# A change to a kernel

A Trainium2 kernel in raw Bass. Each change is traced through the code before it is run; then its result is given, and at the end why.

## The inputs

From the reference program:

~~~python
kernel_name = 'mk_gps_d2_gnn_r8_e9a270'
~~~

The reference program's inputs, by name, type and shape:

~~~text
x: float32 [1250, 512]
src: int32 [21250]
dst: int32 [21250]
L0_gnn_Wl1: float32 [512, 512]
L0_gnn_bl1: float32 [512]
L0_gnn_Wr1: float32 [512, 512]
L0_gnn_Wl2: float32 [512, 512]
L0_gnn_bl2: float32 [512]
L0_gnn_Wr2: float32 [512, 512]
L0_mix_Wq: float32 [512, 512]
L0_mix_Wk: float32 [512, 512]
L0_mix_Wv: float32 [512, 512]
L0_mix_W1: float32 [512, 512]
L0_mix_W2: float32 [512, 512]
L0_ffn_Wg: float32 [512, 8]
L0_ffn_bg: float32 [8]
L0_ffn_W1: float32 [8, 512, 256]
L0_ffn_b1: float32 [8, 256]
L0_ffn_W2: float32 [8, 256, 512]
L0_ffn_b2: float32 [8, 512]
L1_gnn_W1: float32 [512, 1024]
L1_gnn_b1: float32 [1024]
L1_gnn_W2: float32 [1024, 512]
L1_gnn_b2: float32 [512]
L1_mix_W_qk: float32 [1024, 512]
L1_ffn_ln_g: float32 [512]
L1_ffn_ln_b: float32 [512]
L1_ffn_Wq: float32 [512, 512]
L1_ffn_Wk: float32 [512, 512]
L1_ffn_Wv: float32 [512, 512]
L1_ffn_Wo: float32 [512, 512]
L1_ffn_qn_g: float32 [64]
L1_ffn_kn_g: float32 [64]
L1_ffn_gate_W: float32 [512, 8]
L1_ffn_gate_b: float32 [8]
L1_ffn_W1: float32 [8, 512, 256]
L1_ffn_b1: float32 [8, 256]
L1_ffn_W2: float32 [8, 256, 512]
L1_ffn_b2: float32 [8, 512]
~~~

## The kernel

This version passes the check below. Parts that the changes do not touch are left out, as marked.

~~~python
from contextlib import ExitStack
import concourse.bass as bass
from concourse import mybir
F32 = mybir.dt.float32
F32R = mybir.dt.float32r
BF16 = mybir.dt.bfloat16
F16 = mybir.dt.float16
I32 = mybir.dt.int32
ALU = mybir.AluOpType
ACT = mybir.ActivationFunctionType
AX_X = mybir.AxisListType.X
N = 1250
D = 512
TILE = 125
NT = N // TILE
FB = D // 128
# ... lines 17 to 21 left out
WIN = 128
LASTWIN = N - WIN
SETS, ST, SPAN = 34, 5, 48
LASTSPAN = N - SPAN
# ... lines 26 to 32 stand in the diff
def build(nc, x, src, dst, L0_gnn_Wl1, L0_gnn_bl1, L0_gnn_Wr1, L0_gnn_Wl2, L0_gnn_bl2, L0_gnn_Wr2,
          L0_mix_Wq, L0_mix_Wk, L0_mix_Wv, L0_mix_W1, L0_mix_W2,
          L0_ffn_Wg, L0_ffn_bg, L0_ffn_W1, L0_ffn_b1, L0_ffn_W2, L0_ffn_b2,
          L1_gnn_W1, L1_gnn_b1, L1_gnn_W2, L1_gnn_b2, L1_mix_W_qk,
# ... lines 37 to 40 left out
    with ctx:
        def at(name, shape, dt, offset):
            return nc.alloc_sbuf_tensor_at(name, shape, dt, offset=offset)
# ... lines 44 to 48 left out
        class Pair:
            def __init__(self, name, shape, offset, size=None, lo_at=None):
                size = lo_at - offset if lo_at else size or 4 * width(shape[1:])
                self.hi = at(name + "_hi", shape, F32R, offset)
                self.hi32 = AsF32(self.hi)
                self.lo = at(name + "_lo", shape, F32R, offset + size)
                self.lo32 = at(name + "_was", shape, F32, offset + size)
# ... lines 56 to 62 left out
        SLOT = 20480
        S = [A0 + 50016 + SLOT * k for k in range(6)]
# ... lines 65 to 68 left out
        ident = at("ident", [128, 128], F32, M0 + 5024)
# ... lines 70 to 78 left out
        ones2 = at("ones2", [128, 8], F32, m + 960)
        flags = at("flags", [1, 24], I32, m + 992)
        zero = at("zero", [128, 8], F32, m + 1088)
        xn = Pair("xn", [125, NT, D], S[0], SLOT)
        xnT = Pair("xnT", [128, FB, N], S[2], SLOT)
# ... lines 84 to 97 left out
        WB = Pair("WB", [128, FB, D], WB0)
# ... lines 99 to 149 left out
        X1 = at("X1", [125, NT, D], F32, S[5])
# ... lines 151 to 161 left out
        before = at("before", [125, E, E], F32, r0 + 1664)
# ... lines 163 to 166 left out
        owner = at("owner", [125, SLOTS, E - 1], F32, r0 + 2752)
# ... lines 168 to 170 left out
        xs = [at(f"xs{r}", [128, D], F32, S[3] + 9216 + 2048 * r) for r in range(NXS)]
# ... lines 172 to 176 left out
        slotM = at("slotM", [125, NT, SLOTS], F32, S[3] + 16576)
# ... lines 178 to 180 left out
        ids = at("ids", [125, NT], F32, S[3] + 20224)
        idxF = at("idxF", [128, SLOTS], F32, S[3] + 20288)
        idx = at("idx", [128, SLOTS], mybir.dt.uint32, S[3] + 20384)
        over16 = at("over16", [125, NT, SLOTS - 1], F32, S[3] + 14336)
# ... lines 185 to 198 stand in the diff
        bgB = [at(f"bgB{s}", [125, E], F32, GT_[s] + 4352) for s in range(2)]
        iota8 = at("iota8", [125, E], F32, GT_[0] + 4384)
        lgt = [at(f"lgt{s}", [125, NT, E], F32, GT_[s] + 4416) for s in range(2)]
        ex = [at(f"ex{s}", [125, NT, E], F32, GT_[s] + 4736) for s in range(2)]
        cand = at("cand", [125, NT, E], F32, GT_[0] + 5056)
        gred = [at(f"gred{s}", [125, 4, NT], F32, (S[3] + 20064, GT_[1] + 5376)[s]) for s in range(2)]
# ... lines 205 to 214 stand in the diff
        zT = Pair("zT", [128, FB, N], S[2], SLOT)
        h1T = Pair("h1T", [128, FB, N], S[1], lo_at=S[5])
        y3 = Pair("y3", [125, NT, D], S[4], lo_at=S[0])
        xg = [at(f"xg{r}", [125, D], F32, (S[1], S[1] + 2048, S[1] + 16384, S[1] + 18432)[r]) for r in range(WIDE)]
# ... lines 219 to 222 left out
        hxT = Pair("hxT", [128, FB, N], S[2], SLOT)
# ... lines 224 to 248 left out
        WT = {k: dram("WT_" + k, (D, D)) for k in torch_w}
        Xn = dram("x_rows", (N + 1, D))
        Ys = dram("y_slots", (SLOTS * 128, D))
# ... lines 252 to 255 left out
        def sem(name):
            return ctx.enter_context(nc.semaphore(name))
# ... lines 258 to 264 left out
        unit_in = [sem("unit_in0"), sem("unit_in1")]
        wr1_in = sem("wr1_in")
        unit_hi, unit_ready = sem("unit_hi"), sem("unit_ready")
        x_in = [sem(f"x_in{r}") for r in range(WIDE)]
        x_out = [sem(f"x_out{r}") for r in range(WIDE)]
        ln_var, ln_std, ln_xnf, ln_hi = sem("ln_var"), sem("ln_std"), sem("ln_xnf"), sem("ln_hi")
# ... lines 271 to 276 left out
        wt_out = [sem("wt_out0"), sem("wt_out1")]
# ... lines 278 to 281 left out
        pair_hi, pair_lo = sem("pair_hi"), sem("pair_lo")
# ... lines 283 to 294 left out
        w_hi = [sem(f"w{m + 1}_hi") for m in range(2)]
        w_ready = [sem(f"w{m + 1}_ready") for m in range(2)]
        bias_placed = sem("bias_placed")
        x2_sum, xn2_lo = sem("x2_sum"), sem("xn2_lo")
# ... lines 299 to 310 stand in the diff
        y3_hi, y3_ready = sem("y3_hi"), sem("y3_ready")
        x3_sum = sem("x3_sum")
        hx_hi, hx_ready = sem("hx_hi"), sem("hx_ready")
# ... lines 314 to 323 left out
        def plan(key, bank_):
            uses[bank_] += 1
            assert key not in place
            place[key] = (bank_, uses[bank_])
        ring_at = [0]
        def plan_ring(keys, ring=tuple(range(BANKS))):
            for key in keys:
                plan(key, ring[ring_at[0] % len(ring)])
                ring_at[0] += 1
# ... lines 333 to 363 left out
        ring_at[0] = 0
# ... lines 365 to 368 left out
        def still_made(eng, g):
            if g in BY_DVE:
                eng.wait_ge(still_by_dve, BY_DVE.index(g) + 1)
# ... lines 372 to 379 left out
        plan(("lg", 0), 7)
        ring_at[0] = 0
        for i in range(NT + 1):
            if i < NT:
                plan_ring([("a2", i)], (0, 1, 2, 3, 4, 5, 6))
            if i >= 1:
                plan_ring([("xt", 1, i - 1)], (0, 1, 2, 3, 4, 5, 6))
        ring_at[0] = 0
# ... lines 388 to 394 stand in the diff
        UNITS += [("Wqk1", 1), ("Wqk0", 0), ("gW1a", 1), ("gW2a", 0), ("gW1b", 1), ("gW2b", 0)]
        UNITS += [("aWv", 1), ("aWq", 0), ("aWk", 1)]
        WIDE_STAGES = ["xn", "xm0", "xa3", "xm1"]
        X_LOADS = ["x", "xmix", "xr2", "xq", "xa3", "xm1"]
        X_STORES = ["xmix", "xn", "xm0", "xq", "xa3", "xm1"]
        PARTS = [[i for i in range(NT) if i * WIDE // NT == r] for r in range(WIDE)]
        def plan_moe(s):
# ... lines 402 to 411 left out
            for b in range(BANKS):
                uses[b] += 4 * (PAIRS - 1)
            hd(7)
# ... lines 415 to 428 stand in the diff
            if g > 0:
                plan_ring([(k, i) for i in (2 * g - 2, 2 * g - 1) for k in ("dn", "mx")])
        plan_ring([("z", f, c) for f in range(FB) for c in range(3)])
# ... lines 432 to 434 left out
        for i in range(NT + 3):
            if i < NT:
                plan_ring([("a3", i)])
            if 2 <= i < NT + 2:
                plan_ring([("xt", 4, i - 2)])
# ... lines 440 to 497 left out
        ring_at[0] = 0
# ... lines 499 to 513 left out
        def bank(key):
            return PS[:, place[key][0], :]
        def completed(eng, key, later=0):
            b, n = place[key]
            eng.wait_ge(filled[b], later + n)
        def carried(eng, key, later=0):
            b, n = place[key]
            eng.wait_ge(drained[b], later + n)
        def drain(ins, key):
            ins.then_inc(drained[place[key][0]], 1)
        def natural(w):
            return w.rearrange("(b p) n -> p b n", p=128)
# ... lines 526 to 543 left out
        def x_stored(eng, key):
            r, n = out_no[key]
            eng.wait_ge(x_out[r], 16 * n)
        unit_no, landed = {}, [0, 0]
# ... lines 548 to 552 left out
        def unit_split(eng, name):
            eng.wait_ge(unit_ready, unit_no[name][2])
# ... lines 555 to 560 left out
        def _(sp):
# ... lines 562 to 566 left out
            sp.dma_start(rawk[:], natural(L0_mix_Wk)).then_inc(rawk_in, 16)
# ... lines 568 to 578 left out
            for i in range(2, NT):
                sp.wait_ge(ln_xnf, i - 1)
                load_x(("x", i), xin, i)
                if i == 2:
                    sp.dma_start(W1p.lo32[:], natural(L0_mix_W1)).then_inc(unit_in[0], 16)
                    sp.dma_start(raw2[:], natural(L0_mix_W2)).then_inc(raw2_in, 16)
                elif i == 3:
                    sp.dma_start(Wvp.lo32[:], natural(L0_mix_Wv)).then_inc(unit_in[1], 16)
                elif i == 4:
                    load_vectors()
                elif i == 5:
                    sp.dma_start(rawq[:], natural(L0_mix_Wq)).then_inc(rawq_in, 16)
            def load_raw(n):
                sp.dma_start(wraw[n % 2][:], natural(torch_w[names[n]])).then_inc(wraw_in[n % 2], 16)
            def store_transpose(n):
# ... lines 594 to 597 left out
                sp.dma_start(natural(WT[names[n]]), wout[n % 2][:]).then_inc(wt_out[n % 2], 16)
# ... lines 599 to 603 left out
            def load_unit(name, view):
                region = unit_no[name][0]
                sp.dma_start((WA, WB)[region].lo32[:], view).then_inc(unit_in[region], 16)
# ... lines 607 to 615 left out
            def load_transposed(name):
                n = names.index(name)
                sp.wait_ge(wt_out[n % 2], 16 * (n // 2 + 1))
                load_unit(name, natural(WT[name]))
# ... lines 620 to 622 left out
            for i in range(NT + 1):
# ... lines 624 to 632 left out
                if i >= 1:
# ... lines 634 to 640 left out
                    if i == NT - 1:
                        completed(sp, ("q", NT - 1))
                        sp.wait_ge(wt_out[1], 16)
                        sp.dma_start(WB.lo32[:], natural(WT["Wr1"])).then_inc(wr1_in, 16)
# ... lines 645 to 661 left out
            sp.dma_start(WgP[0].lo32[:], natural(L0_ffn_Wg)).then_inc(moe_in[0], 16)
# ... lines 663 to 680 left out
            for e in range(E):
                sp.dma_start(W2all[:, e, :, :], natural(L0_ffn_W2[e])).then_inc(moe_placed, 16)
            xnv = Xn[0:N, :].rearrange("(t p) d -> t p d", p=TILE)
            for i in range(NT):
                r, n = out_no[("xn", i)]
                sp.wait_ge(ln_xnf, lnno[(1, i)] + 1)
# ... lines 687 to 697 left out
            completed(sp, ("a2", NT - 1))
            for e in range(E):
                sp.dma_start(W1all[:, e, :, :], natural(L0_ffn_W1[e])).then_inc(moe_placed, 16)
# ... lines 701 to 716 stand in the diff
            for i in range(NT - WIDE, NT):
                x_stored(sp, ("xm0", i))
            for i in range(NT + 1):
                if i < NT:
                    if i >= 2:
                        x_stored(sp, ("xq", i - 2))
# ... lines 723 to 726 left out
                if i == NT - 1:
                    completed(sp, ("q2", NQ - 1, FB - 1))
                    load_unit("gW2a", natural(L1_gnn_W2[0:D, :]))
            completed(sp, ("h1", 0, FB - 1, 2))
            load_unit("gW1b", natural(L1_gnn_W1[:, D:2 * D]))
            completed(sp, ("yy", 0, NT - 1))
            load_unit("gW2b", natural(L1_gnn_W2[D:2 * D, :]))
            completed(sp, ("h1", 1, FB - 1, 2))
            load_unit("aWv", natural(L1_ffn_Wv))
# ... lines 736 to 738 left out
            stream("xa3", "xq", xev, xfv, xg, lambda i: sp.wait_ge(x3_sum, i + 1),
                   lambda i: sp.wait_ge(ln_xnf, lnno[(3, i)] + 1))
# ... lines 741 to 743 left out
            sp.dma_start(Wo.lo32[:], natural(L1_ffn_Wo)).then_inc(wo_in, 16)
# ... lines 745 to 749 left out
            sp.dma_start(WgP[1].lo32[:], natural(L1_ffn_gate_W)).then_inc(moe_in[1], 16)
# ... lines 751 to 766 left out
        def _(pool):
# ... lines 768 to 787 left out
            def split(name):
                region, landed_, _ = unit_no[name]
                pair = unit_pair(name)
                pool.wait_ge(unit_in[region], landed_)
                rounded(pair).then_inc(unit_hi, 1)
                pool.wait_ge(unit_hi, unit_no[name][2])
                pool.tensor_tensor(pair.lo[:], pair.lo32[:], pair.hi32[:], ALU.subtract).then_inc(unit_ready, 1)
# ... lines 795 to 819 left out
            def split_gate_weights(s):
                pool.wait_ge(moe_in[s], 48)
                for n, pair in enumerate((WgP[s], b2P[s])):
                    rounded(pair).then_inc(wg_hi, 1)
                    pool.wait_ge(wg_hi, n + 1)
                    pool.tensor_tensor(pair.lo[:], pair.lo32[:], pair.hi32[:], ALU.subtract).then_inc(wg_ready, 1)
            def split_experts(s):
                def part(e, e_, m):
# ... lines 828 to 832 left out
                    pool.tensor_tensor(pair.lo[:], pair.lo32[:], pair.hi32[:], ALU.subtract).then_inc(w_ready[m], 1)
# ... lines 834 to 857 left out
            for i in range(NT - WIDE, NT):
                x_stored(pool, ("xn", i))
            for n in range(SLOTS):
                if n >= NXS:
                    completed(pool, ("xA", n - NXS))
                pool.indirect_dma_start(out=xs[n % NXS][:], out_offset=None, in_=Xn[:],
                                        in_offset=bass.IndirectOffsetOnAxis(ap=idx[:, n:n + 1], axis=0))\
                    .then_inc(rows_in[n % NXS], 16)
            def x_plus_acc(s, i):
                carried(pool, ("eo", s, 6, i))
# ... lines 868 to 905 stand in the diff
                    .then_inc(xs_whole, 1)
            for name in ("gW1a", "gW2a", "gW1b", "gW2b", "aWv", "aWq", "aWk"):
                split(name)
# ... lines 909 to 980 left out
        def _(act):
            def hi(key, dst_, src_):
                completed(act, key)
                act_his.append(key)
                act.activation(dst_, src_, ACT.Copy).then_inc(hi_done, 1)
            def ln_sqrt(s, i):
                n = lnno[(s, i)]
                st = LNS[n % 2]
                act.wait_ge(ln_var, n + 1)
                act.activation(st[:, 9:10], st[:, 8:9], ACT.Sqrt).then_inc(ln_std, 1)
            def ln_T_hi(s, i, T):
                key = ("xt", s, i)
                hi(key, T.hi[:, :, i * TILE:(i + 1) * TILE],
                   bank(key)[:, 0:FB * TILE].rearrange("p (b n) -> p b n", b=FB))
            def work_hi(key):
# ... lines 996 to 998 left out
                elif key[0] == "mi":
                    b = key[1]
                    act.wait_ge(mi_sum, b + 1)
                    act.activation(MI.hi[:, b, :], MI.lo32[:, b, :], ACT.Copy).then_inc(mi_hi, 1)
# ... lines 1003 to 1005 left out
            for i in range(NT + 1):
                if i + 1 < NT:
                    ln_sqrt(0, i + 1)
                if i < NT:
                    act.wait_ge(ln_xnf, i + 1)
                    act.activation(xn.hi[:, i, :], xnf[i % 2][:], ACT.Copy).then_inc(ln_hi, 1)
# ... lines 1012 to 1015 left out
            def k_exp(b):
# ... lines 1017 to 1020 left out
                for c, (o, w) in enumerate(CH):
                    drain(act.activation(kT[b % 2][:, o:o + w], bank(("k", b, c))[:, 0:w], ACT.Exp,
# ... lines 1023 to 1026 left out
            def context_hi(b):
                carried(act, ("cx", b))
                act.activation(ctxp.hi[:, b, :], cxt[:], ACT.Copy).then_inc(cx_hi, 1)
            k_exp(0)
            for b in range(FB):
# ... lines 1032 to 1047 left out
                drain(act.activation(c1f[:], bank(("c1", b)), ACT.Copy), ("c1", b))
            c1_turned(FB - 1)
            def q_exp(i):
# ... lines 1051 to 1054 left out
                drain(act.activation(qe[i % 2][:], bank(("q", i))[0:TILE, :], ACT.Exp,
# ... lines 1056 to 1058 left out
            for i in range(NT):
                if i + 1 < NT:
                    q_exp(i + 1)
                for key in torch_after(i):
# ... lines 1063 to 1065 left out
                    if n >= 2 and ib == 0:
                        act.wait_ge(wt_out[n % 2], 16 * (n // 2))
                    drain(act.activation(wout[n % 2][:, ib, :], bank(key), ACT.Copy), key)
# ... lines 1069 to 1072 left out
            act.activation(AT[:, 0:4, :], zero[0:TILE, 0:1].broadcast_to((TILE, 4 * N))
                           .rearrange("p (j n) -> p j n", j=4), ACT.Copy).then_inc(at_zero, 1)
            act.wait_ge(wt_out[0], 16 * 3)
            act.wait_ge(wt_out[1], 16 * 3)
# ... lines 1077 to 1107 left out
            def pair_high():
                act.wait_ge(wr1_in, 16)
                act.activation(WB.hi[:], WB.lo32[:], ACT.Copy).then_inc(pair_hi, 1)
# ... lines 1111 to 1134 left out
            for f in range(FB):
                for c, (o, w) in enumerate(CH):
                    n += 1
                    act.wait_ge(a1_sum, n)
                    act.activation(hT.hi[:, f, o:o + w], hT.lo32[:, f, o:o + w], ACT.Relu).then_inc(a1_hi, 1)
# ... lines 1140 to 1153 left out
            def gate_exp(s):
                act.wait_ge(lg_less, s + 1)
                act.activation(ex[s][:], lgt[s][:], ACT.Exp).then_inc(lg_exp, 1)
            def acc_starts(s):
                for c, (o, w) in enumerate(CH):
                    hi(("gt", s, c), gT[s].hi[:, o:o + w], bank(("gt", s, c))[0:E, 0:w])
                for i in range(NT):
                    key = ("ac", s, i)
                    completed(act, key)
                    drain(act.activation(acc[:, i, :], bank(key)[0:TILE, :], ACT.Copy), key)
# ... lines 1164 to 1182 left out
            for n in range(SLOTS + 3):
                if n < SLOTS:
# ... lines 1185 to 1188 left out
                    drain(act.activation(xsT[n % 2][:], bank(key).rearrange("p (b n) -> p b n", b=FB), ACT.Copy), key)
                if 0 <= n - 2 < SLOTS:
                    m = n - 2
                    key = ("xC", m)
                    completed(act, key)
                    if m >= 2:
# ... lines 1195 to 1223 stand in the diff
            def q_exps(g, f):
                act.wait_ge(q_min, g * FB + f + 1)
                q_ = q2[g % 2].lo32[:, f, :]
                act.activation(q_, q_, ACT.Exp).then_inc(q_exped, 1)
            def q_his(g, f):
                carried(act, ("q2", g, f))
                act.activation(q2[g % 2].hi[:, f, :], q2[g % 2].lo32[:, f, :], ACT.Copy).then_inc(q_hi, 1)
            for g in range(NQ):
# ... lines 1232 to 1236 left out
                for i in (2 * g, 2 * g + 1):
                    act.wait_ge(xs_scaled, i + 1)
                    act.activation(xn2.hi[:, i, :], xn2.lo32[:, i, :], ACT.Copy).then_inc(xs_hi, 1)
            for n, (f, c) in enumerate(HX):
                o, w = CH[c]
                carried(act, ("z", f, c))
                act.activation(zT.hi[:, f, o:o + w], zT.lo32[:, f, o:o + w], ACT.Copy).then_inc(z_hi, 1)
            x_stored(act, ("xq", NT - 2))
            x_stored(act, ("xq", NT - 1))
            for hf in range(2):
                for f, c in HX:
# ... lines 1248 to 1254 left out
                    act.activation(h1T.hi[:, f, o:o + w], h1T.lo32[:, f, o:o + w], ACT.Copy).then_inc(h1_hi, 1)
                for i in range(NT):
                    key = ("yy", hf, i)
                    if hf == 0:
                        completed(act, key)
                        drain(act.activation(y3.lo32[:, i, :], bank(key)[0:TILE, :], ACT.Copy,
                                             scale=dinc[:, i:i + 1]), key)
                    else:
                        carried(act, key)
                        act.activation(y3.hi[:, i, :], y3.lo32[:, i, :], ACT.Copy).then_inc(y3_hi, 1)
            def gained(i):
# ... lines 1266 to 1274 left out
                act.activation(hxT.hi[:, :, sl], hxT.lo32[:, :, sl], ACT.Copy).then_inc(hx_hi, 1)
            def v_out(i):
                completed(act, ("pv", i))
                drain(act.activation(V32[:, i, :], bank(("pv", i))[0:TILE, :], ACT.Copy), ("pv", i))
# ... lines 1279 to 1307 left out
            for n, (s, w, i) in enumerate(UNIT_TILES):
# ... lines 1309 to 1318 left out
                act.activation(dst_[down, odd, sl], t_[down], ACT.Copy, scale=g_[down]).then_inc(hi_done, 1)
                if n + 2 < len(UNIT_TILES):
                    roots(UNIT_TILES[n + 2][0], UNIT_TILES[n + 2][2])
                if w == "k":
                    act.wait_ge(hi_done, len(act_his))
                    act.activation(KA[down, even, sl], KA32[up, even, sl], ACT.Copy)
                    act.activation(KA[up, odd, sl], KA32[down, odd, sl], ACT.Copy).then_inc(k_twice, 1)
# ... lines 1326 to 1331 left out
            def sums(n):
# ... lines 1333 to 1339 left out
                act.activation(SUM[down, 0:w], bank(("ov", b, c, 1))[up, 0:w], ACT.Copy).then_inc(sums_out, 1)
            def out_hi(n):
# ... lines 1342 to 1345 left out
                act.activation(OT[:, b, 0, o:o + w], OT32[:, b, 1, o:o + w], ACT.Copy).then_inc(ot_hi, 1)
            def tops(n):
# ... lines 1348 to 1355 left out
                drain(act.activation(QX[n % 2][0:1, 1, 0:w], bank(key)[32:33, 0:w], ACT.Copy), key)
            tops(0)
            for g, (b, c, a, j) in enumerate(STEPS):
# ... lines 1359 to 1363 left out
                drain(act.activation(P[g % NP][:, off:w], bank(key)[0:TILE, off:w], ACT.Exp), key)
# ... lines 1365 to 1377 left out
        def _(dve):
            steps = [0]
            def blk(t, w=TILE):
                return slice(t * w, (t + 1) * w)
# ... lines 1382 to 1385 left out
            def lo(key, dst_, src_, hi_):
                dve_los.append(key)
                dve.wait_ge(hi_done, len(dve_los))
                drain(dve.tensor_tensor(dst_, src_, hi_, ALU.subtract), key)
            def ln_stats(s, i, x_):
                n = lnno[(s, i)]
                st = LNS[n % 2]
                if n >= 2:
                    dve.wait_ge(ln_xnf, n - 1)
# ... lines 1395 to 1397 left out
            def ln_norm(s, i, x_, xnf_):
                n = lnno[(s, i)]
                st = LNS[n % 2]
                dve.wait_ge(ln_std, n + 1)
                link(dve.reciprocal(st[:, 10:11], st[:, 9:10]))
                dve.tensor_scalar(xnf_, x_, st[:, 6:7], st[:, 10:11], ALU.subtract, ALU.mult).then_inc(ln_xnf, 1)
# ... lines 1404 to 1407 left out
            def work_lo(key):
# ... lines 1409 to 1415 left out
                elif key[0] == "mi":
# ... lines 1417 to 1421 left out
                    dve.tensor_tensor(MI.lo32[:, b, sl], MI.lo32[:, b, sl], ident[:], ALU.add).then_inc(mi_sum, 1)
# ... lines 1423 to 1429 left out
            for i in range(NT + 1):
# ... lines 1431 to 1433 left out
                if i < NT:
# ... lines 1435 to 1438 left out
                    dve.wait_ge(ln_hi, i + 1)
# ... lines 1440 to 1454 left out
            def context(b):
# ... lines 1456 to 1462 left out
                dve.tensor_tensor(ctxp.lo[:, b, :], cxt[:], ctxp.hi32[:, b, :], ALU.subtract).then_inc(cx_ready, 1)
# ... lines 1464 to 1668 left out
            def a2_x(i):
# ... lines 1670 to 1673 left out
                drain(dve.scalar_tensor_tensor(out=X1[:, i, :], in0=bank(("a2", i))[0:TILE, :],
# ... lines 1675 to 1685 left out
            def logits_less_max(s):
# ... lines 1687 to 1701 left out
                dve.tensor_tensor(lgt[s][:], lgt[s][:], over(gred[s][:, 0, :]), ALU.subtract).then_inc(lg_less, 1)
# ... lines 1703 to 1714 left out
            def hidden_parts(s, e, e_, later):
                h = hE[e % 2]
                for n, (f, c) in enumerate([(f, c) for f in range(2) for c in range(3)]):
                    o, w = CH[c]
                    carried(dve, ("hd", s, e, f, c), later)
                    dve.tensor_copy(h.hi[:, f, o:o + w], h.lo32[:, f, o:o + w]).then_inc(hid_hi, 1)
                    dve.wait_ge(hid_hi, e_ * 6 + (n + 1))
                    dve.tensor_tensor(h.lo[:, f, o:o + w], h.lo32[:, f, o:o + w], h.hi32[:, f, o:o + w],
                                      ALU.subtract).then_inc(hid_ready, 1)
# ... lines 1724 to 1752 left out
            dve.tensor_tensor(hot[:], cand[:], over(gred[0][:, 3, :]), ALU.is_equal).then_inc(routed, 1)
# ... lines 1754 to 1795 left out
            drain(dve.tensor_scalar(idxF[:], bank(key)[:, 0:SLOTS], float(N), None, ALU.add), key)
# ... lines 1797 to 1811 left out
            for n in range(SLOTS + 3):
# ... lines 1813 to 1821 left out
                if 0 <= n - 3 < SLOTS:
                    m = n - 3
                    e = dve.value_load(slotE[0:1, m:m + 1], min_val=0, max_val=E - 1)
                    key = ("xD", m)
                    completed(dve, key)
                    if m >= NXS:
                        dve.wait_ge(ys_out[m % NXS], 16 * (m // NXS))
                    drain(dve.tensor_tensor(ysl[m % NXS][:], bank(key),
                                            B2all[:, bass.ds(e, 1), :].rearrange("p a n -> p (a n)"), ALU.add), key)
            def last_added(s, i):
                key = ("eo", s, 7, i)
                dve.wait_ge(x2_sum, i + 1)
                completed(dve, key)
# ... lines 1835 to 1881 stand in the diff
            def q_mins(g, f):
                completed(dve, ("q2", g, f))
                dve.tensor_scalar(q2[g % 2].lo32[:, f, :], bank(("q2", g, f))[:, 0:QC], 0.0, None, ALU.min)\
# ... lines 1885 to 1890 left out
            def q_los(g, f):
                q_ = q2[g % 2]
                dve.wait_ge(q_hi, g * FB + f + 1)
                dve.tensor_tensor(q_.lo[:, f, :], q_.lo32[:, f, :], q_.hi32[:, f, :], ALU.subtract).then_inc(q_ready, 1)
# ... lines 1895 to 1928 left out
            for n, (f, c) in enumerate(HX):
# ... lines 1930 to 1935 left out
                dve.tensor_tensor(zT.lo[:, f, o:o + w], z_, zT.hi32[:, f, o:o + w], ALU.subtract).then_inc(z_ready, 1)
            for hf in range(2):
                for n, (f, c) in enumerate(HX):
                    o, w = CH[c]
                    dve.wait_ge(h1_hi, hf * len(HX) + n + 1)
                    dve.tensor_tensor(h1T.lo[:, f, o:o + w], h1T.lo32[:, f, o:o + w], h1T.hi32[:, f, o:o + w],
                                      ALU.subtract).then_inc(h1_ready, 1)
                if hf == 0:
                    continue
                for i in range(NT):
# ... lines 1946 to 1952 left out
                    dve.tensor_tensor(y3.lo[:, i, :], y_, y3.hi32[:, i, :], ALU.subtract).then_inc(y3_ready, 1)
# ... lines 1954 to 1959 left out
            for i in range(NT + 1):
# ... lines 1961 to 1974 left out
                if i < NT:
                    ln_norm(3, i, xg[i % WIDE][:], xnA[i % 2][:])
                    dve.wait_ge(ln_xnf, lnno[(3, i)] + 1)
# ... lines 1978 to 2073 left out
            def out_lo(n):
# ... lines 2075 to 2077 left out
                dve.tensor_tensor(OT[:, b, 1, o:o + w], OT32[:, b, 1, o:o + w], OT[:, b, 0, o:o + w].bitcast(F32),
                                  ALU.subtract).then_inc(ot_ready, 1)
# ... lines 2080 to 2104 left out
            dve.tensor_tensor(gate[:], ex[1][:], over(gred[1][:, 2, :]), ALU.mult).then_inc(gate_ready, 1)
# ... lines 2106 to 2109 left out
        def _(pe):
# ... lines 2111 to 2114 left out
            def opened(key, later=0):
                b, n = place[key]
                if n > 1:
                    pe.wait_ge(drained[b], later + (n - 1))
                return PS[:, b, :]
            def done(ins, key):
                ins.then_inc(filled[place[key][0]], 1)
# ... lines 2122 to 2124 left out
            def blk(b, w=128):
                return slice(b * w, (b + 1) * w)
# ... lines 2127 to 2130 left out
            def ln_T(s, i, xnf_):
                pe.wait_ge(ln_xnf, lnno[(s, i)] + 1)
                o = opened(("xt", s, i))
                for b in range(FB):
                    ins = pe.transpose(o[:, blk(b, TILE)], xnf_[:, blk(b)], ident[0:TILE, 0:TILE])
                done(ins, ("xt", s, i))
# ... lines 2137 to 2276 left out
            def beside(key):
                if key == ("y1", 0):
                    unit_split(pe, "Wl1")
                if key == ("r1", 0, 0):
                    pe.wait_ge(pair_lo, 1)
# ... lines 2282 to 2457 left out
            def slot_turned(n):
                pe.wait_ge(rows_in[n % NXS], 16 * (n // NXS + 1))
# ... lines 2460 to 2463 left out
            def slot_hidden(n):
# ... lines 2465 to 2471 left out
                done(ins, ("xB", n))
            def slot_hidden_turned(n):
                carried(pe, ("xB", n))
                o = opened(("xC", n))
                for f in range(2):
                    ins = pe.transpose(o[:, blk(f)], hid[n % 2][:, blk(f)], ident[:])
                done(ins, ("xC", n))
            def slot_out(n):
                e = pe.value_load(slotE[0:1, n:n + 1], min_val=0, max_val=E - 1)
                carried(pe, ("xC", n))
                o = opened(("xD", n))
# ... lines 2483 to 2485 left out
                                    start=(f == 0), stop=(f == 1))
                done(ins, ("xD", n))
            for n in range(SLOTS + 3):
# ... lines 2489 to 2508 stand in the diff
                    if i == NT - 1:
# ... lines 2510 to 2524 stand in the diff
                    if g == 1:
                        carried(pe, ("kv", FB - 1))
                        carried(pe, ("ks",))
                    pe.wait_ge(q_ready, g * FB)
                    q_ = q2[(g - 1) % 2]
                    for t in range(2):
                        i = 2 * g - 2 + t
                        product(("dn", i), opened(("dn", i))[0:TILE, 0:2],
                                [(of(q_, al, b, blk(t, TILE)), of(ksum, al, b, al)) for b in range(FB)])
# ... lines 2534 to 2538 left out
            def _(fast_):
                for f, c in HX:
                    counts_moving(("z", f, c), xn2, f, c, fast_)
# ... lines 2542 to 2691 left out
~~~

## The check

Each version is built for the chip and then run in the instruction-level simulator with its race detector on. The run must end, and the outputs must be finite and agree with the reference within bounds. A version can fail by a data race, a semaphore race, a deadlock, NaN or inf, wrong values, a read of memory that it has not written, or a refusal by the build. The simulator fills memory that was never written with NaN and refuses most reads of bytes that still belong to an earlier tile.

## Change 1, to the kernel above

~~~diff
--- before.py
+++ after.py
@@ -26,7 +26,6 @@
 NMOVE, NSTILL, BEHIND = 8, 4, 2
 SLOTS = 17
 NXS = 3
-NYG = 6
 EPS = 1e-5
 BANKS = 8
 WIDE = 4
@@ -185,14 +184,14 @@
         xnS = at("xnS", [125, NT, D], F32, S[4])
         xsT = [at(f"xsT{r}", [128, FB, 128], F32, S[4] + 2048 * r) for r in range(2)]
         ysl = [at(f"ysl{r}", [128, D], F32, S[4] + 4096 + 2048 * r) for r in range(NXS)]
-        yg = [at(f"yg{r}", [125, D], F32, S[1] + 2048 * r + 4096 * (r // 4)) for r in range(NYG)]
+        yg = [at(f"yg{r}", [125, D], F32, S[1] + 2048 * r) for r in range(NXS)]
+        rawq1 = at("rawq1", [128, FB, D], F32, S[4] + 10240)
         zeros = at("zeros", [128, D], F32, S[4] + 14336)
         acc = at("acc", [125, NT, D], F32, S[0])
         hE = [Pair(f"hE{r}", [128, 2, N], S[4 + r], 10016) for r in range(2)]
         W1P = [Pair(f"mW1{r}", [128, FB, HID], (WA0, WB0)[r]) for r in range(2)]
         W2P = [Pair(f"mW2{r}", [128, 2, D], (WA0, WB0)[r] + 8192) for r in range(2)]
         X3 = at("X3", [125, NT, D], F32, S[1])
-        xnm = [at(f"xnm{r}", [125, D], F32, S[1] + 8192 + 2048 * r) for r in range(2)]
         GT_ = [S[3], A0 + 40000]
         WgP = [Pair(f"WgP{s}", [128, FB, E], GT_[s], 128) for s in range(2)]
         b2P = [Pair(f"b2P{s}", [E, 1, D], GT_[s] + 256) for s in range(2)]
@@ -205,10 +204,11 @@
         gT = [Pair(f"gT{s}", [E, N], (S[5], A0)[s], 5024) for s in range(2)]
         xn2 = Pair("xn2", [125, NT, D], S[4], lo_at=S[0])
         QC = 2 * TILE
-        kx = [at(f"kx{r}", [125, D], F32, S[1] + 2048 * r) for r in range(3)]
-        kacc = at("kacc", [125, D], F32, S[1] + 6144)
-        kp = [Pair(f"kp{r}", [125, D], S[1] + 8192 + 4096 * r) for r in range(2)]
-        ksum = Pair("ksum", [128, FB, 2], S[1] + 16384)
+        kx = [at(f"kx{r}", [125, D], F32, S[1] + 6144 + 2048 * r) for r in range(2)]
+        kp = [Pair(f"kp{r}", [125, D], S[1] + 10240 + 4096 * r) for r in range(2)]
+        ksrow = at("ksrow", [2, D], F32, S[1] + 18432)
+        onesK = at("onesK", [125, 64], F32R, S[2] + 20032)
+        ksum = Pair("ksum", [128, FB, 2], S[3] + 20288)
         kv = Pair("kv", [128, FB, D], S[5])
         xq = [at(f"xq{r}", [125, D], F32, S[5] + 16384 + 2048 * r) for r in range(2)]
         q2 = [Pair(f"q2_{r}", [128, FB, QC], S[1] + 8064 * r, 4032) for r in range(2)]
@@ -299,12 +299,11 @@
         moe_placed, routed = sem("moe_placed"), sem("routed")
         lg_tiles = sem("lg_tiles")
         rows_in = [sem(f"rows_in{r}") for r in range(NXS)]
-        taken_in = [sem(f"taken_in{r}") for r in range(NXS)]
         ys_out = [sem(f"ys_out{r}") for r in range(NXS)]
         x2_done = sem("x2_done")
         k_min, k_exped, k_hi, k_ready, k_used = (sem(n) for n in ("k_min", "k_exped", "k_hi", "k_ready", "k_used"))
         q_min, q_exped, q_hi, q_ready = (sem(n) for n in ("q_min", "q_exped", "q_hi", "q_ready"))
-        kacc_done, self_loops = sem("kacc_done"), sem("self_loops")
+        ones_k, self_loops = sem("ones_k"), sem("self_loops")
         xs_whole, xs_scaled, xs_hi, xs_ready = (sem(n) for n in ("xs_whole", "xs_scaled", "xs_hi", "xs_ready"))
         z_hi, z_ready = sem("z_hi"), sem("z_ready")
         h1_hi, h1_ready = sem("h1_hi"), sem("h1_ready")
@@ -388,7 +387,7 @@
         plan_ring([("rk",), ("iv",)])
         for n in range(SLOTS + 3):
             plan_ring([(k, n - back) for back, k in enumerate(("xA", "xB", "xC", "xD")) if 0 <= n - back < SLOTS])
-        plan_ring([("xt", 2, i) for i in range(NT)])
+        plan_ring([("xt", 2, i) for i in range(NT)], (0,))
         lnno = {(s, i): NT * s + i for s in range(3) for i in range(NT)}
         lnno |= {(3 + s, i): 3 * NT + 2 * i + s for s in range(2) for i in range(NT)}
         UNITS = [("W1", 0), ("Wv", 1), ("Wl1", 0), ("Wl2", 0), ("Wr2", 1)]
@@ -415,14 +414,15 @@
             eo(6)
             eo(7)
         PAIRS = E // 2 - 1
-        LOW = (0, 1, 2, 3)
         for b in range(FB):
             plan(("kv", b), 4 + b)
-        plan_ring([("k2", i) for i in range(NT)], LOW)
+        ring_at[0] = 0
+        plan_ring([("k2", i) for i in range(NT)], (1, 2))
+        plan(("ka",), 3)
         plan(("ks",), 3)
         ring_at[0] = 0
         NQ = N // QC
-        QKAT = 5
+        SPLITQ = 5
         for g in range(NQ + 1):
             if g < NQ:
                 plan_ring([("q2", g, f) for f in range(FB)])
@@ -701,16 +701,20 @@
             sp.dma_start(B1all[:].rearrange("p e n -> p (e n)"), over_parts(L0_ffn_b1, E * HID)).then_inc(moe_placed, 16)
             carried(sp, ("a2", NT - 1))
             sp.dma_start(B2all[:].rearrange("p e n -> p (e n)"), over_parts(L0_ffn_b2, E * D)).then_inc(moe_placed, 16)
+            for i in range(NT - WIDE, NT):
+                x_stored(sp, ("xn", i))
+            completed(sp, ("xt", 1, NT - 1))
+            sp.wait_ge(wt_out[names.index("Wqk1") % 2], 16 * (names.index("Wqk1") // 2 + 1))
+            sp.dma_start(rawq1[:], natural(WT["Wqk1"])).then_inc(unit_in[1], 16)
             for n in range(SLOTS):
                 carried(sp, ("xD", n))
                 sp.dma_start(Ys[128 * n:128 * (n + 1), :], ysl[n % NXS][:]).then_inc(ys_out[n % NXS], 16)
-            load_transposed("Wqk1")
+            load_transposed("Wqk0")
             xdv = xd.rearrange("(t p) d -> t p d", p=TILE)
             for i in range(NT):
                 r, n = out_no[("xm0", i)]
                 sp.wait_ge(x2_done, i + 1)
                 sp.dma_start(xdv[i], X1[:, i, :]).then_inc(x_out[r], 16)
-            load_transposed("Wqk0")
             completed(sp, ("k2", NT - 1))
             load_unit("gW1a", natural(L1_gnn_W1[:, 0:D]))
             xev, xfv = (a.rearrange("(t p) d -> t p d", p=TILE) for a in (xe, xf))
@@ -868,38 +872,29 @@
                 x_landed(pool, ("xm1", i))
                 pool.tensor_tensor(X3[:, i, :], X3[:, i, :], acc[:, i, :], ALU.add).then_inc(x2_sum, 1)
             def row_taken(t):
-                if t % NYG < NXS:
-                    return rows_in[t % NYG], 16 * (len(range(t % NYG, SLOTS, NXS)) + t // NYG + 1)
-                return taken_in[t % NYG - NXS], 16 * (t // NYG + 1)
+                return rows_in[t % NXS], 16 * (len(range(t % NXS, SLOTS, NXS)) + t // NXS + 1)
             def gather(t):
-                if t >= NYG:
-                    pool.wait_ge(x2_done, t - NYG + 1)
-                pool.indirect_dma_start(out=yg[t % NYG][:], out_offset=None, in_=Ys[:],
+                if t >= NXS:
+                    pool.wait_ge(x2_done, t - NXS + 1)
+                pool.indirect_dma_start(out=yg[t % NXS][:], out_offset=None, in_=Ys[:],
                                         in_offset=bass.IndirectOffsetOnAxis(ap=pos[:, t:t + 1], axis=0))\
                     .then_inc(row_taken(t)[0], 16)
             for r in range(NXS):
                 pool.wait_ge(ys_out[r], 16 * len(range(r, SLOTS, NXS)))
             completed(pool, ("xD", SLOTS - 1))
             carried(pool, ("xD", SLOTS - 1))
-            for t in range(NYG):
+            for t in range(NXS):
                 gather(t)
+            pool.memset(onesK[:].bitcast(F32), 1.0).then_inc(ones_k, 1)
             for i in range(NT):
+                completed(pool, ("xt", 2, i))
                 pool.wait_ge(ln_hi, NT + i + 1)
-                pool.tensor_tensor(xn2.lo[:, i, :], xnm[i % 2][:], xn2.hi32[:, i, :], ALU.subtract)\
+                pool.tensor_tensor(xn2.lo[:, i, :], xn2.lo32[:, i, :], xn2.hi32[:, i, :], ALU.subtract)\
                     .then_inc(xn2_lo, 1)
-                if i + NYG < NT:
-                    gather(i + NYG)
-            pool.wait_ge(xn2_lo, NT)
-            completed(pool, ("xt", 2, NT - 1))
-            for i in range(NT - WIDE, NT):
-                x_stored(pool, ("xm0", i))
-            pool.memset(kacc[:], 0.0).then_inc(kacc_done, 1)
-            for i in range(NT):
-                if i == 1:
+                if i + NXS < NT:
+                    gather(i + NXS)
+                if i == SPLITQ:
                     split("Wqk0")
-                carried(pool, ("k2", i))
-                pool.wait_ge(kacc_done, i + 1)
-                pool.tensor_tensor(kacc[:], kacc[:], kx[i % 3][:], ALU.add).then_inc(kacc_done, 1)
             completed(pool, ("kv", FB - 1))
             for i in range(NT):
                 pool.tensor_tensor(xn2.lo32[:, i, :], xn2.hi32[:, i, :], xn2.lo[:, i, :].bitcast(F32), ALU.add)\
@@ -1195,29 +1190,31 @@
                         completed(act, ("xD", m - 2))
                     drain(act.activation(hidT[m % 2][:], bank(key)[:, 0:HID].rearrange("p (f n) -> p f n", f=2),
                                          ACT.Relu), key)
-            def qk_high(b):
-                if b == 0:
-                    act.wait_ge(unit_in[1], unit_no["Wqk1"][1])
-                act.activation(WB.hi[:, b, :], WB.lo32[:, b, :], ACT.Copy).then_inc(pair_hi, 1)
-            ln_sqrt(2, 0)
-            for i in range(NT + 1):
-                if i >= 1:
-                    ln_T_hi(2, i - 1, xnT)
-                if i < NT:
-                    act.wait_ge(ln_xnf, lnno[(2, i)] + 1)
-                    act.activation(xn2.hi[:, i, :], xnm[i % 2][:], ACT.Copy).then_inc(ln_hi, 1)
-                if i + 1 < NT:
-                    ln_sqrt(2, i + 1)
-                if 0 <= i - QKAT < FB:
-                    qk_high(i - QKAT)
-            act.wait_ge(xn2_lo, NT)
-            for i in range(NT):
-                act.wait_ge(k_min, i + 1)
-                act.activation(kx[i % 3][:], kx[i % 3][:], ACT.Exp).then_inc(k_exped, 1)
+            act.wait_ge(unit_in[1], unit_no["Wqk1"][1])
+            completed(act, ("xD", SLOTS - 1))
+            for b in range(FB):
+                act.activation(WB.hi[:, b, :], rawq1[:, b, :], ACT.Copy).then_inc(pair_hi, 1)
+            def k_high(i):
                 carried(act, ("k2", i))
                 if i >= 2:
                     act.wait_ge(k_used, i - 1)
-                act.activation(kp[i % 2].hi[:], kx[i % 3][:], ACT.Copy).then_inc(k_hi, 1)
+                act.activation(kp[i % 2].hi[:], kx[i % 2][:], ACT.Copy).then_inc(k_hi, 1)
+            ln_sqrt(2, 0)
+            for i in range(NT + 4):
+                if 0 <= i - 3 < NT:
+                    k_high(i - 3)
+                if 0 <= i - 1 < NT:
+                    ln_T_hi(2, i - 1, xnT)
+                if 0 <= i - 2 < NT:
+                    act.wait_ge(k_min, i - 1)
+                    act.activation(kx[i % 2][:], kx[i % 2][:], ACT.Exp).then_inc(k_exped, 1)
+                if i < NT:
+                    act.wait_ge(ln_xnf, lnno[(2, i)] + 1)
+                    act.activation(xn2.hi[:, i, :], xn2.lo32[:, i, :], ACT.Copy).then_inc(ln_hi, 1)
+                if i + 1 < NT:
+                    ln_sqrt(2, i + 1)
+            for i in range(NT - WIDE, NT):
+                x_stored(act, ("xm0", i))
             for b in range(FB):
                 hi(("kv", b), kv.hi[:, b, :], bank(("kv", b)))
             hi(("ks",), ksum.hi[:], bank(("ks",))[:, 0:2 * FB].rearrange("p (b a) -> p b a", b=FB))
@@ -1835,47 +1832,43 @@
                 drain(dve.scalar_tensor_tensor(out=X3[:, i, :], in0=bank(key)[0:TILE, :], scalar=gate[:, i, 7:8],
                                                in1=X3[:, i, :], op0=ALU.mult, op1=ALU.add), key)
             def row_landed(t):
-                if t % NYG < NXS:
-                    dve.wait_ge(rows_in[t % NYG], 16 * (len(range(t % NYG, SLOTS, NXS)) + t // NYG + 1))
-                else:
-                    dve.wait_ge(taken_in[t % NYG - NXS], 16 * (t // NYG + 1))
+                dve.wait_ge(rows_in[t % NXS], 16 * (len(range(t % NXS, SLOTS, NXS)) + t // NXS + 1))
             def x2_(i):
                 row_landed(i)
-                dve.scalar_tensor_tensor(out=X1[:, i, :], in0=yg[i % NYG][:], scalar=gred[0][:, 2, i:i + 1],
+                dve.scalar_tensor_tensor(out=X1[:, i, :], in0=yg[i % NXS][:], scalar=gred[0][:, 2, i:i + 1],
                                          in1=X1[:, i, :], op0=ALU.mult, op1=ALU.add).then_inc(x2_done, 1)
                 dve.wait_ge(x2_done, i + 1)
                 ln_stats(2, i, X1[:, i, :])
-            def qk_low(b):
+            for b in range(FB):
                 dve.wait_ge(pair_hi, b + 2)
-                dve.tensor_tensor(WB.lo[:, b, :], WB.lo32[:, b, :], WB.hi32[:, b, :], ALU.subtract).then_inc(pair_lo, 1)
+                dve.tensor_tensor(WB.lo[:, b, :], rawq1[:, b, :], WB.hi32[:, b, :], ALU.subtract).then_inc(pair_lo, 1)
+            def k_below(i):
+                completed(dve, ("k2", i))
+                dve.tensor_scalar(kx[i % 2][:], bank(("k2", i))[0:TILE, :], 0.0, None, ALU.min).then_inc(k_min, 1)
+            def k_above(i):
+                dve.wait_ge(k_exped, i + 1)
+                drain(dve.scalar_tensor_tensor(out=kx[i % 2][:], in0=bank(("k2", i))[0:TILE, :], scalar=0.0,
+                                               in1=kx[i % 2][:], op0=ALU.max, op1=ALU.add), ("k2", i))
+            def k_low(i):
+                dve.wait_ge(k_hi, i + 1)
+                dve.tensor_tensor(kp[i % 2].lo[:], kx[i % 2][:], kp[i % 2].hi32[:], ALU.subtract).then_inc(k_ready, 1)
             x2_(0)
-            for i in range(NT + 1):
+            for i in range(NT + 4):
+                if 0 <= i - 2 < NT:
+                    k_below(i - 2)
+                if 0 <= i - 3 < NT:
+                    k_low(i - 3)
                 if i < NT:
-                    if i >= 2:
-                        completed(dve, ("xt", 2, i - 2))
-                        dve.wait_ge(xn2_lo, i - 1)
-                    ln_norm(2, i, X1[:, i, :], xnm[i % 2][:])
-                    if i + 1 < NT:
-                        x2_(i + 1)
-                if i >= 1:
+                    ln_norm(2, i, X1[:, i, :], xn2.lo32[:, i, :])
+                if i + 1 < NT:
+                    x2_(i + 1)
+                if 0 <= i - 1 < NT:
                     ln_T_lo(2, i - 1, xnT)
-                if 0 <= i - QKAT < FB:
-                    qk_low(i - QKAT)
-            for i in range(NT - WIDE, NT):
-                x_stored(dve, ("xm0", i))
-            for i in range(NT):
-                key = ("k2", i)
-                ps = bank(key)[0:TILE, :]
-                completed(dve, key)
-                if i >= 3:
-                    dve.wait_ge(kacc_done, i - 1)
-                    dve.wait_ge(k_ready, i - 2)
-                dve.tensor_scalar(kx[i % 3][:], ps, 0.0, None, ALU.min).then_inc(k_min, 1)
-                dve.wait_ge(k_exped, i + 1)
-                drain(dve.scalar_tensor_tensor(out=kx[i % 3][:], in0=ps, scalar=0.0, in1=kx[i % 3][:],
-                                               op0=ALU.max, op1=ALU.add), key)
-                dve.wait_ge(k_hi, i + 1)
-                dve.tensor_tensor(kp[i % 2].lo[:], kx[i % 3][:], kp[i % 2].hi32[:], ALU.subtract).then_inc(k_ready, 1)
+                if 0 <= i - 2 < NT:
+                    k_above(i - 2)
+            key = ("ka",)
+            completed(dve, key)
+            drain(dve.tensor_copy(ksrow[:], bank(key)[0:2, :]), key)
             for b in range(FB):
                 lo(("kv", b), kv.lo[:, b, :], bank(("kv", b)), kv.hi32[:, b, :])
             lo(("ks",), ksum.lo[:], bank(("ks",))[:, 0:2 * FB].rearrange("p (b a) -> p b a", b=FB), ksum.hi32[:])
@@ -2489,20 +2482,18 @@
                 for back, part in enumerate((slot_turned, slot_hidden, slot_hidden_turned, slot_out)):
                     if 0 <= n - back < SLOTS:
                         part(n - back)
-            for i in range(NT):
-                ln_T(2, i, xnm[i % 2])
             def k2_tile(i):
+                carried(pe, ("xt", 2, i))
                 product(("k2", i), opened(("k2", i))[0:TILE, :],
                         [(of(xnT, al, kb, blk(i, TILE)), of(WB, al, kb, al)) for kb in range(FB)])
-            for i in range(NT):
-                carried(pe, ("xt", 2, i))
-            pe.wait_ge(pair_lo, FB + 1)
-            k2_tile(0)
-            pe.wait_ge(xn2_lo, NT)
-            for i in range(NT):
-                if i + 1 < NT:
-                    k2_tile(i + 1)
+            def kv_tile(i):
+                pe.wait_ge(xn2_lo, i + 1)
                 pe.wait_ge(k_ready, i + 1)
+                o = opened(("ka",)) if i == 0 else bank(("ka",))
+                pe.matmul(o[0:64, :], onesK[:], kp[i % 2].hi[:], start=(i == 0), stop=False)
+                ins = pe.matmul(o[0:64, :], onesK[:], kp[i % 2].lo[:], start=False, stop=(i == NT - 1))
+                if i == NT - 1:
+                    done(ins, ("ka",))
                 for b in range(FB):
                     o = opened(("kv", b)) if i == 0 else bank(("kv", b))
                     ins = mm3(o, of(kp[i % 2], al, blk(b)), of(xn2, al, i, al), i == 0, i == NT - 1)
@@ -2510,15 +2501,28 @@
                         done(ins, ("kv", b))
                 if i < NT - 1:
                     ins.then_inc(k_used, 1)
-            pe.wait_ge(kacc_done, NT + 1)
-            o = opened(("ks",))
-            for b in range(FB):
-                ins = pe.matmul(o[:, 2 * b:2 * b + 2], kacc[:, blk(b)], ones2[0:TILE, 0:2], start=True, stop=True)
-            done(ins, ("ks",))
+            def ks_turned():
+                carried(pe, ("ka",))
+                o = opened(("ks",))
+                for b in range(FB):
+                    ins = pe.transpose(o[:, 2 * b:2 * b + 2], ksrow[0:2, blk(b)], ident[0:2, 0:2])
+                done(ins, ("ks",))
+            pe.wait_ge(ones_k, 1)
+            for i in range(NT + 3):
+                if i < NT:
+                    ln_T(2, i, xn2.lo32[:, i, :])
+                if i == 1:
+                    pe.wait_ge(pair_lo, FB + 1)
+                if 0 <= i - 1 < NT:
+                    k2_tile(i - 1)
+                if 0 <= i - 3 < NT:
+                    kv_tile(i - 3)
             unit_split(pe, "Wqk0")
             for g in range(NQ + 1):
                 if g < NQ:
                     for f in range(FB):
+                        if (g, f) == (0, 3):
+                            ks_turned()
                         product(("q2", g, f), opened(("q2", g, f))[:, 0:QC],
                                 [(of(WA, al, kb, blk(f)), of(xnT, al, kb, blk(g, QC))) for kb in range(FB)])
                 if g > 0:
~~~

### Trace

1. The hunks in order.
 - Constants: NYG goes.
 - Buffers: `yg` shrinks to 3 slots at S[1]+0..6144. `rawq1` is new at S[4]+10240..18432. `xnm` and `kacc` go. `kx` is two slots at S[1]+6144..10240, `kp` S[1]+10240..18432, `ksrow` S[1]+18432..20480, `onesK` S[2]+20032..20288, `ksum` S[3]+20288..20352.
 - Semaphores: `taken_in` and `kacc_done` go, `ones_k` is new.
 - PSUM: `xt`2 only in bank 0, `k2` in banks 1 and 2, `ka` then `ks` in bank 3, `kv` still in 4 to 7.
 - SP: Wqk1 lands in `rawq1` before the slot stores, and Wqk0 loads before the X1 stores.
 - Pool: three-slot gathers, `onesK` memset, in-place `xn2.lo`, no sum of k.
 - ACT, DVE, PE: the norm, k2 and kv loops merge into one skewed loop, and PE forms the k sum.

2. Does `rawq1` hit live bytes? `xnS` covers S[4]; its stores are waited by `x_stored(sp, ("xn", i))` and its PE reads by `completed(sp, ("xt", 1, NT - 1))`. `xsT` and `ysl` end at 10240, so the slot phase does not touch it. `zeros` at 14336..16384 does overlap; its writer and readers are in lines left out, so this stays open. The transposed weight is waited with the same formula that `load_transposed` prints.

3. Who reads `rawq1` before it is overwritten? `xn2.hi` tiles 5 to 8 lie at S[4]+10240..18432. ACT reads `rawq1` earlier in its own queue. DVE reads it in `WB.lo` before `x2_(0)`, and ACT's tile 5 write waits `ln_xnf` for tile 5, incremented later on DVE. The VectorE queue is strict FIFO per the Trainium skill (Tensor engine page), so those reads precede. `ysl` at 4096..10240 is under tiles 2 to 4: `ln_xnf` follows a gather, and Pool gathers only after every `ys_out`. Ordered.

4. Is WB free when ACT writes it? ACT waits `completed(act, ("xD", SLOTS - 1))`, which ends all PE slot reads. `W1all` is loaded after `completed(sp, ("a2", NT - 1))`; its address is left out, but it is a PE operand. That wait does not order DVE's last read of `B2all`, whose address is also left out. `pair_hi` reaches b+2 after Wr1's one; DVE waits b+2, PE waits FB+1. Counts agree.

5. `xn2.lo32` in place: DVE writes tile i, ACT reads it for `hi`, PE transposes it, then Pool overwrites it. Pool waits `completed(pool, ("xt", 2, i))` and `ln_hi` NT+i+1, so both readers are done. The first write follows `x2_(0)`, hence all slots. Pool's removed `wait_ge(xn2_lo, NT)` also guarded its own later reads of `xn2.lo`. Now `completed(pool, ("kv", FB - 1))` stands there, and PE waited `xn2_lo` i+1 for all ten tiles first. Transitively ordered.

6. Gathers: t=0..2 are free; gather(3) waits `x2_done` 1, the read of yg[0]; gather(9) waits 7, the read of tile 6 in yg[0]. `rows_in[0]` has 6 slot uses, so tile 0 waits 16·7 and tile 3 16·8; the second DMA is issued after the first was waited and consumed, so no two in flight share a semaphore.

7. Does the skewed loop deadlock? DVE trip i: k_below(i-2), k_low(i-3), ln_norm(i), x2_(i+1), ln_T_lo(i-1), k_above(i-2). At i=0 DVE needs only sqrt(0). PE trip 1 needs xt(0) drained in bank 0: DVE trip 1. At i=5, k_below(3) needs k2(3), PE trip 4, after xt(3) is drained in DVE trip 4. k_low(2) needs ACT k_high(2), first in ACT trip 5, which needs k_above(2) in DVE trip 4 and `k_used` 1, PE trip 3. kv_tile(2), PE trip 5, needs k_ready 3 (DVE trip 5) and xn2_lo 3. Each wait points back or to an earlier place in the same trip. Pool's `split("Wqk0")` comes after xn2_lo 6, and SP's load precedes the X1 stores, needing only xD drained. The last trips 12 finish k_high(9), k_low(9) and kv_tile(9). No cycle.

8. `kx` with two slots: k_below(j) in trip j+2 overwrites kx[j%2], read last by k_low(j-2) in trip j+1, which itself waited ACT's k_high(j-2). ACT's exp waits `k_min` i-1 = j+1. `kp[j%2].hi` waits `k_used` j-1, the kv matmuls of j-2; DVE's `lo` follows through `k_hi`. For `kp` that is closed by `act.wait_ge(k_used, i - 1)`.

9. PSUM: xt in bank 0 is reopened only after DVE drained it; k2 alternates 1 and 2 with DVE the only reader. `ka` starts once in bank 3 and accumulates alone. No other open group shares a bank, so no `first_mm` clears its bits.

10. `ks`: every row of ka is the sum over 125 partitions of hi+lo, `ksrow` takes two rows, and [2,128] transposes into [128,2]. Both columns equal the old product with `ones2`. PE runs it before q2(0,3), the first later user of bank 3 (q2(0,0..2) use 0 to 2). `carried(pe, ("ka",))` waits DVE's copy, which needs nothing from q2. ACT's `hi(("ks",))` and DVE's `lo` follow kv in the same order on both lists.

11. Later overlap: kv in S[5] replaces X1. ACT waits every `x_stored(act, ("xm0", i))` before writing it; DVE's writes follow `hi_done`, so its removed waits are covered. q2[1] at S[1]+8064 covers `kx`/`kp`, but DVE's kv drains precede it. `ksum` lies past xnT.lo's end at 20000 and before idx at 20384; idxF under it is dead. `onesK` lies past xnT.hi's end.

12. Operands: `onesK` is F32R, its bytes written by a memset through `bitcast(F32)`, waited by `pe.wait_ge(ones_k, 1)`. 1.0 needs no rounding. Whether the builder wants a rounded producer, the Trainium skill does not say. [125,64] against [125,512] fits one bank; GpSimd touches SBUF only.

13. Weighing: no printed line gives a fault. The riskiest new access is the early `rawq1` load over S[4], closed for `xnS` by the `xn` and `xt` 1 waits and for overwriting by `ln_xnf`; the unseen use of `zeros`, and to a lesser degree `onesK` and `B2all`, keep some doubt, chiefly of a race. The forecast is a pass.

Verdict before the run: it passes the check (chance of passing: 73 in 100).

### Result

The version passed the check.

## Why change 1 passed

A near version failed with a data race:

~~~text
RaceCondition: Single-core race (core 0)
WRITE(rawq1_226) without proper synchronization with prior op READ(xnS_217) which is PE instruction #2269, but this WRITE is only synchronized with PE instructions through #2268. The current op is SDMA packets on HWDGE queue of SP (qSPDynamicHW) engines 0,1,2,3,4,5,6,7,8,9,10,11,12,13,14,15 (#100 on engine 0).
Prior Instruction I-12195 :  PE Matmult wait:S[drained4]>=27 out=[dt.float32@PS_set+2048:[[4096, 128], [1, 125]]] in=[dt.float32@ident_50_set:[[128, 125], [1, 125]], dt.float32@xnS_217_set+4096:[[5120, 125], [1, 128]]] start_tensor_calc=True stop_tensor_calc=True is_transpose=True tile_size=(128, 128) tile_position=(0, 0) 
[cut]
~~~

From that version to this one:

~~~diff
--- before.py
+++ after.py
@@ -704,4 +704,5 @@
             for i in range(NT - WIDE, NT):
                 x_stored(sp, ("xn", i))
+            completed(sp, ("xt", 1, NT - 1))
             sp.wait_ge(wt_out[names.index("Wqk1") % 2], 16 * (names.index("Wqk1") // 2 + 1))
             sp.dma_start(rawq1[:], natural(WT["Wqk1"])).then_inc(unit_in[1], 16)
~~~

The easiest place to break is the early load of `rawq1`, at S[4]+10240, inside `xnS` (S[4], 20480 bytes a partition). PE reads `xnS` when it transposes the tiles of norm 1, and the DRAM stores of those rows read it too. Waiting for the stores with `x_stored(sp, ("xn", i))` says nothing about PE.

The near version lacked only `completed(sp, ("xt", 1, NT - 1))`. Its message names WRITE(rawq1_226) against READ(xnS_217) by PE instruction #2269, a transpose, while the load was ordered with PE only through #2268. Its operand starts at element 4096 of `xnS`, so it is the first of tile 8's four transposes. `rawq1` covers tiles 5 to 8, so that transpose and the three after it were left uncovered. The added line waits on `filled` of the bank of tile 9, the last tile, which `done(ins, ("xt", s, i))` raises on the last of the tile's four transposes. PE matmuls complete in program order (the Trainium skill, Tensor engine page), so that increment covers all earlier transposes.

The deciding rule, from the message: a DMA write into reused bytes must be ordered after every earlier reader, on each engine that reads. At the other end, ACT's and DVE's reads of `rawq1` precede the `ln_xnf` that lets `xn2.hi` overwrite it.

The trace in hindsight. The forecast was right. Step 2 decided it: it named both readers of `xnS` and the two waits, and the near version shows the second is needed. Step 6's counts hold: `rows_in[0]` has 6 slot uses, so tile 0 waits 112 and tile 3 waits 128. Step 11's `ksum` check holds: 20288 to 20352 lies past 20000 and before `idx` at 20384. Step 7's "At i=0 DVE needs only sqrt(0)" is too narrow: `x2_(1)` in the same trip also waits for the gather of tile 1. Pool issues that gather before its loop, so the conclusion of no cycle stands. Steps 2, 4, 11 and 12 rested partly on left-out lines or an unstated builder rule: the use of `zeros`, the place of `B2all`, the last use of `idxF`, and the rounding rule for `onesK`. The pass settles these for the checker only; on a chip they are not run.

To carry over. When a load is moved earlier into bytes of a buffer that several engines read, list each reader and find a wait for each one; a wait for the DRAM stores of that buffer does not cover PE's transposes of it.
